# A change to a kernel

A Trainium2 kernel in raw Bass. Each change is traced through the code before it is run; then its result is given, and at the end why.

## The inputs

From the reference program:

~~~python
kernel_name = 'mk_gnn_resnorm_d1_gnn_r8_3a8f78'
_drawn_inputs = setup_inputs
def setup_inputs(seed: int=0):
    np.random.seed(seed)
    _w = jnp.asarray
    def _rec_inputs():
        import jax
        import jax.numpy as jnp
        _gk = jax.random.key(seed)
        x = -8.776e-05 + 1 * jax.random.normal(jax.random.fold_in(_gk, 1), (6250, 256), jnp.float32)
        _s = jax.random.randint(jax.random.fold_in(_gk, 2), (100000,), 0, 6250, jnp.int32)
        _d = jax.random.randint(jax.random.fold_in(_gk, 3), (100000,), 0, 6250, jnp.int32)
        _loop = jnp.arange(6250, dtype=jnp.int32)
        src = jnp.concatenate([_s, _d, _loop])
        dst = jnp.concatenate([_d, _s, _loop])
        _o = jnp.argsort(dst, stable=True)
        src = src[_o]
        dst = dst[_o]
        edge_type_16 = jax.random.randint(jax.random.fold_in(_gk, 12), (206250,), 0, 16, jnp.int32)
        edge_weight1 = jax.random.uniform(jax.random.fold_in(_gk, 13), (206250, 1), jnp.float32, 0.0, 0.999998)
        return (x, src, dst, edge_type_16, edge_weight1)
    x, src, dst, edge_type_16, edge_weight1 = _rec_inputs()
    def _L0_gnn_setup():
        import jax, jax.numpy as jnp
        import numpy as np
        N_NODES = 2500
        N_EDGES = 40000
        NUM_RELS = 16
        IN_FEAT = 256
        OUT_FEAT = 256
        key = jax.random.key(seed)
        k_h, k_w, k_n, k_s, k_d, k_r = jax.random.split(key, 6)
        h = jax.random.normal(k_h, (N_NODES, IN_FEAT), dtype=jnp.float32)
        weight = jax.random.normal(k_w, (NUM_RELS, IN_FEAT, OUT_FEAT), dtype=jnp.float32)
        norm = jax.random.uniform(k_n, (N_EDGES, 1), dtype=jnp.float32)
        src = jax.random.randint(k_s, (N_EDGES,), 0, N_NODES, dtype=jnp.int32)
        dst = jax.random.randint(k_d, (N_EDGES,), 0, N_NODES, dtype=jnp.int32)
        rel_type = jax.random.randint(k_r, (N_EDGES,), 0, NUM_RELS, dtype=jnp.int32)
        return {'h': h, 'weight': weight, 'norm': norm, 'src': src, 'dst': dst, 'rel_type': rel_type}
    _L0_gnn_all = _L0_gnn_setup()
    _L0_gnn_in = {k: v for k, v in _L0_gnn_all.items() if k in ('weight',)}
    del _L0_gnn_all
    return {'x': x, 'src': src, 'dst': dst, 'edge_type_16': edge_type_16, 'edge_weight1': edge_weight1, 'L0_gnn_weight': _L0_gnn_in['weight']}
def setup_inputs(seed=0):
    import zlib
    import numpy as np
    out = dict(_drawn_inputs(seed))
    spreads = {}
    factors = {}
    for name, (base, spread) in spreads.items():
        noise = np.random.default_rng([zlib.crc32(name.encode()), seed]).standard_normal(out[name].shape)
        drawn = base * np.exp(spread * noise) if base else spread * noise
        out[name] = jnp.asarray(drawn.astype(out[name].dtype))
    for name, factor in factors.items():
        out[name] = (out[name] * factor).astype(out[name].dtype)
    return out
~~~

## The kernel

This version passes the check below. Parts that the changes do not touch are left out, as marked.

~~~python
from contextlib import ExitStack
from itertools import count
from math import ceil, sqrt
import concourse.bass as bass
from concourse import mybir
ALU = mybir.AluOpType
ACT = mybir.ActivationFunctionType
AX_X = mybir.AxisListType.X
F32 = mybir.dt.float32
F32R = mybir.dt.float32r
I32 = mybir.dt.int32
P = 128
EPS = 1e-5
SB = 128
UNIT = 1
SPREAD = 3.9
def windows(nodes, edges):
    degree = edges / nodes
    sigma = sqrt(degree)
    tiles = ceil((degree * SB + SPREAD * sigma * sqrt(SB)) / P)
    spans = []
    for b in range(0, SB, UNIT):
        first = degree * b - SPREAD * sigma * sqrt(b)
        last = degree * (b + UNIT) + SPREAD * sigma * sqrt(b + UNIT)
        spans.append((max(0, int(first // P)), min(tiles - 1, int(last // P))))
    found = []
    for t in range(tiles):
        units = [b for b, (first, last) in enumerate(spans) if first <= t <= last]
        found.append((UNIT * units[0], UNIT * (units[-1] + 1)))
    return found
def build(nc, x, src, dst, rel, norm, weight, out):
    N, F = x.shape
    E = src.shape[0]
    R = weight.shape[0]
    KH = F // P
    NB = ceil(N / SB)
    LAST = N - (NB - 1) * SB
    WIN = windows(N, E)
    CT = len(WIN)
    CE = CT * P
    WMAX = max(end - first for first, end in WIN) * R
    GN = 512 // R
    GROUPS = SB // GN
    OPEN = 2
    RING = 15
    ROWS = 35
    BATCH = 5
    SROW = 330
    SROWS = E // SROW
    SP = 125
    SC = SROWS // SP
    TAIL = 2 * CE
    FIRST_AT, TOTAL_AT, HITS_AT = 64, 160, 192
    PAD_DST = 1 << 19
    assert NB % 2 == 1 and 2 * CT % ROWS == 0
    assert ROWS >= 2 * BATCH and CT % BATCH == 0 and GROUPS % OPEN == 0
    assert SROWS * SROW == E and SP * SC == SROWS and NB <= P and TAIL <= E
    group_tiles = []
    for g in range(GROUPS):
        hit = [t for t, (first, end) in enumerate(WIN) if first < (g + 1) * GN and end > g * GN]
        group_tiles.append((hit[0], hit[-1]))
    EVAC_LAG = 4
    SLOTS = 3
    CONVERT, TURN, COPY, KEYS, HITS, LATE = range(6)
    FIRST_PREPARE = (20, 21, 23, 25, 27, 31)
    SECOND_PREPARE = (1, 2, 4, 6, 8, 12)
    PREPARE = (16, 18, 22, 27, 29, 8)
    AHEAD = (2, 2, 2, 2, 2, 1)
    SEEK_ROW, SEEK_GATHER, SEEK_EDGE, SEEK_TURN, SEEK_TABLE = 2, 5, 10, 11, 13
    WEIGHTS_AT = {2 * n + 1: n for n in range(R)}
    WEIGHTS_BEFORE = 7
    OPTIONAL = (CT - 2, CT - 1)
    CONFIRM = 3
    PRODUCT_FROM = 4
    NORM_AT = 10
    products_after = []
    done_products = 0
    for t in range(CT):
        upto = 0 if t < PRODUCT_FROM else ceil(KH * R * (t - PRODUCT_FROM + 1) / (CT - PRODUCT_FROM))
        products_after.append(upto - done_products)
        done_products = upto
    LAST_PRODUCTS = [2 if PRODUCT_FROM <= t < PRODUCT_FROM + KH * R // 2 else 0 for t in range(CT)]
    DIRECT = 4
    ET = 125
    NT = E // ET
    NR = 125
    NN = N // NR
    assert NT * ET == E and NN * NR == N and KH * P == F and ET <= P
    acc = nc.dram_tensor("acc", [N, F], F32, kind="Internal").ap()
    tail = nc.dram_tensor("tail", [4, TAIL + CE], I32, kind="Internal").ap()
    norm_i = norm.rearrange("e a -> (e a)").bitcast(I32)
    with ExitStack() as ctx:
        def sb(name, shape, dt=F32):
            return ctx.enter_context(nc.sbuf_tensor(name, shape, dt))
        fast = ExitStack()
        def sbf(name, shape, dt=F32):
            return fast.enter_context(nc.sbuf_tensor(name, shape, dt))
        def sem(name):
            return ctx.enter_context(nc.semaphore(name))
# ... lines 100 to 119 left out
        raw_f = sb("raw_f", [CT, 3, P])
        meta = sb("meta", [P, SLOTS, 4, CT])
        idx = sb("idx", [P, SLOTS, CT], I32)
        key_a = sb("key_a", [P, CT])
        key = sb("key", [P, SLOTS, CT])
# ... lines 125 to 134 left out
        spread = sb("spread", [P, RING, WMAX])
# ... lines 136 to 148 left out
        a_hi = sbf("a_hi", [P, 2, KH, R, SB], F32R)
        a_lo = sbf("a_lo", [P, 2, KH, R, SB], F32R)
# ... lines 151 to 175 left out
        ps_a = ctx.enter_context(nc.psum_tensor("ps_a", [P, OPEN, KH, GN * R], F32))
        ps_m = ctx.enter_context(nc.psum_tensor("ps_m", [P, 512], F32))
        ps_i = ctx.enter_context(nc.psum_tensor("ps_i", [P, 512], F32))
        ps_z = ctx.enter_context(nc.psum_tensor("ps_z", [P, 2, 512], F32))
        ps_f = ps_m[:, 256:512]
        iota = ps_i[:, 0:WMAX]
# ... lines 182 to 222 left out
        keys_made = sem("keys_made")
        spreads_made = sem("spreads_made")
        tiles_summed = sem("tiles_summed")
        a_upper_made = sem("a_upper_made")
        products_made = sem("products_made")
        own_rows_in = sem("own_rows_in")
# ... lines 229 to 237 left out
        count_ended = sem("count_ended")
        rstd_made = sem("rstd_made")
        key_steps = sem("key_steps")
        window_bases_made = sem("window_bases_made")
        window_widths_made = sem("window_widths_made")
        columns_made = sem("columns_made")
        optional_rows_in = sem("optional_rows_in")
        optional_hits_ready = sem("optional_hits_ready")
        optional_hits_summed = sem("optional_hits_summed")
        w_upper_made = sem("w_upper_made")
        w_lower_made = sem("w_lower_made")
        a_lower_made = sem("a_lower_made")
        rows_in = [sem(f"rows_in{t}") for t in range(CT)]
        weights_in = [sem(f"weights_in{n}") for n in range(2)]
        block = ctx.enter_context(nc.Block())
        G = slice(0, ET)
        def wait(eng, s, b, per, more):
            if b * per + more > 0:
                eng.wait_ge(s, b * per + more)
        def blocks(eng, one):
            for k in range(NB + 2):
                one(k, k < NB, 1 <= k <= NB, 2 <= k)
        def rows_slot(b, t):
            return (b * CT + t) % ROWS
        def ring_slot(b, t):
            return (b * CT + t) % RING
        def fast_sync(sp):
            def load_edges(first, arrays):
                for a, v in enumerate(arrays):
                    sp.dma_start(raw[:, a, :], v[bass.ds(first, CE)].rearrange("(j p) -> j p", p=P)).then_inc(
                        edges_in, 16)
            def raw_left(b):
                sp.wait_ge(edges_converted, b)
                sp.wait_ge(edges_turned, b)
            def load_weights(n):
                if n >= 2:
                    sp.wait_ge(w_lower_made, n - 1)
                sp.dma_start(w_raw[:, n % 2, :, :], weight[n, :, :].rearrange("(k p) n -> p k n", p=P)).then_inc(
                    weights_in[n % 2], 16)
# ... lines 277 to 292 left out
            load_edges(sp.value_load(first_i[0:1, 2:3], min_val=0, max_val=E - CE), edges)
            for a, v in enumerate(edges):
                sp.dma_start(tail[a, 0:TAIL].rearrange("(p e) -> p e", p=64),
                             v[E - TAIL:E].rearrange("(p e) -> p e", p=64)).then_inc(tail_written, 16)
# ... lines 297 to 308 left out
            for b in range(NB - 4, NB):
# ... lines 310 to 316 left out
                sp.wait_ge(rows_normalised, b)
                rows_of = min(SB, N - b * SB)
                sp.dma_start(out[(b - 1) * SB:b * SB, :], z_out[:, :]).then_inc(rows_out, 16)
                sp.dma_start(xr[0:rows_of, :], x[b * SB:b * SB + rows_of, :]).then_inc(own_rows_in, 16)
# ... lines 321 to 323 left out
        def fast_pool(pool):
            pool.memset(ident[:, :], 0.0).then_inc(constants_made, 1)
            pool.iota(bound_row[:, :], [[SB, NB]], base=0, channel_multiplier=0,
                      allow_small_or_imprecise_dtypes=True).then_inc(constants_made, 1)
            pool.iota(bound_col[:, :], [[0, 1]], base=0, channel_multiplier=SB,
                      allow_small_or_imprecise_dtypes=True).then_inc(constants_made, 1)
            pool.wait_ge(constants_made, 3)
# ... lines 331 to 333 left out
            pool.memset(pad_i[:, 1, :], PAD_DST).then_inc(padding_made, 1)
            pool.iota(block_base[:, :], [[SB * R, NB + 1]], base=0, channel_multiplier=0,
                      allow_small_or_imprecise_dtypes=True).then_inc(constants_made, 1)
            pool.iota(col_iota[:, :], [[1, WMAX]], base=0, channel_multiplier=0,
                      allow_small_or_imprecise_dtypes=True).then_inc(constants_made, 1)
            for width, t0, t1 in runs([(end - first) * R for first, end in WIN]):
                pool.memset(win_width[:, t0:t1], float(width)).then_inc(window_widths_made, 1)
            gathered = [pool.alloc_register(f"gathered{t}") for t in OPTIONAL]
            def gather(b, t):
                index = direct_idx[:, t:t + 1] if b == 0 and t < DIRECT else idx[:, b % SLOTS, t:t + 1]
                pool.indirect_dma_start(rows[:, rows_slot(b, t), :], None, x,
                                        bass.IndirectOffsetOnAxis(ap=index, axis=0)).then_inc(
                                            rows_in[t], 16)
            def confirm():
                for t, arrived in zip(OPTIONAL, gathered):
                    pool.wait_ge(rows_in[t], arrived)
                pool.sem_inc(optional_rows_in, 1)
            def gather_block(b, sums, products, rows_):
                if not sums:
                    return
                for t in range(CT):
                    if b == 0 and t == 0:
                        pool.wait_ge(direct_idx_in, 16)
                    if t == (DIRECT if b == 0 else 0):
                        wait(pool, keys_made, b, 1, 1)
                    if t % BATCH == 0:
                        wait(pool, tiles_summed, b, CT, t + BATCH - ROWS)
                    if t == CONFIRM and b > 0:
                        confirm()
                    if b == 0:
                        if t == SEEK_GATHER:
                            pool.wait_ge(hit_row_made, 1)
                            pool.indirect_dma_start(hit_dst[0:NB, :], None, dst.rearrange("(r e) -> r e", e=SROW),
                                                    bass.IndirectOffsetOnAxis(ap=hit_row_i[0:NB, :], axis=0),
                                                    bounds_check=SROWS - 1, oob_is_err=False).then_inc(hit_row_in, 16)
                        gather(b, t)
                        if t in OPTIONAL:
                            pool.reg_mov(gathered[OPTIONAL.index(t)], 16)
                    elif t in OPTIONAL:
                        n = OPTIONAL.index(t)
                        if n == 0:
                            wait(pool, optional_hits_ready, b, 1, 0)
                        edges = pool.value_load(late_hits[0:1, b % SLOTS, n:n + 1], min_val=0, max_val=P)
                        with pool.If(edges > 0):
                            gather(b, t)
                            pool.reg_add(gathered[n], gathered[n], 16)
                    else:
                        gather(b, t)
            blocks(pool, gather_block)
            confirm()
        def fast_vector(dve):
            seek_step = count(1)
            def done(ins):
                ins.then_inc(seek_steps, 1)
                dve.wait_ge(seek_steps, next(seek_step))
            def seek_samples():
                dve.wait_ge(samples_in, 16)
                done(dve.tensor_copy(sample[0:SP, :], sample_i[0:SP, :]))
                for c in range(SC):
                    dve.tensor_scalar(below[0:SP, c, :], bound_row[0:SP, :], sample[0:SP, c:c + 1], None,
                                      ALU.is_gt).then_inc(samples_compared, 1)
            B = slice(0, NB)
            def seek_row():
                dve.wait_ge(samples_counted, 1)
                done(dve.tensor_scalar(hit_row[B, :], ps_f[B, 0:1], -1.0, 0.0, ALU.add, ALU.max))
                dve.tensor_copy(hit_row_i[B, :], hit_row[B, :]).then_inc(hit_row_made, 1)
            def seek_edge():
                dve.wait_ge(hit_row_in, 16)
                done(dve.tensor_scalar(hit_cmp[B, :], hit_dst[B, :], bound_col[B, :], None, ALU.is_lt))
                done(dve.reduce_sum(hit_cnt[B, :], hit_cmp[B, :], axis=AX_X))
                dve.scalar_tensor_tensor(out=first_edge[B, :], in0=hit_row[B, :], scalar=float(SROW),
                                         in1=hit_cnt[B, :], op0=ALU.mult, op1=ALU.add).then_inc(first_edge_made, 1)
            def seek_table():
                dve.wait_ge(first_edge_turned, 1)
                done(dve.tensor_scalar(first_row[0:1, 0:NB - 1], ps_f[0:1, FIRST_AT:FIRST_AT + NB - 1], float(E - CE),
                                       None, ALU.min))
                done(dve.tensor_scalar(first_row[0:1, NB - 1:NB], ps_f[0:1, FIRST_AT + NB - 1:FIRST_AT + NB],
                                       float(-(E - TAIL)), 0.0, ALU.add, ALU.max))
                dve.tensor_copy(first_i[0:1, :], first_row[0:1, :]).then_inc(first_edges_ready, 1)
            def keys(b):
                k = b % SLOTS
                wait(dve, edges_copied, b, 1, 1)
                m = meta[:, k, :, :]
                dve.tensor_copy(idx[:, k, :], m[:, 0, :]).then_inc(keys_made, 1)
                dve.scalar_tensor_tensor(out=key_a[:, :], in0=m[:, 1, :], scalar=float(R), in1=m[:, 2, :],
                                         op0=ALU.mult, op1=ALU.add).then_inc(key_steps, 1)
                wait(dve, key_steps, b, 5, 1)
                base = block_base[:, b:b + 1]
                dve.scalar_tensor_tensor(out=key[:, k, :], in0=key_a[:, :], scalar=base, in1=win_base[:, :],
                                         op0=ALU.subtract, op1=ALU.subtract).then_inc(key_steps, 1)
                wait(dve, key_steps, b, 5, 2)
                dve.tensor_tensor(key_in[:, :], key[:, k, :], win_width[:, :], ALU.is_lt).then_inc(key_steps, 1)
                wait(dve, key_steps, b, 5, 3)
                wait(dve, optional_hits_summed, b, 1, -1)
                dve.scalar_tensor_tensor(out=key_hit[:, :], in0=key[:, k, :], scalar=0.0, in1=key_in[:, :],
                                         op0=ALU.is_ge, op1=ALU.mult).then_inc(key_steps, 1)
                wait(dve, key_steps, b, 5, 4)
                dve.reduce_sum(hits[:, :], key_hit[:, :], axis=AX_X).then_inc(key_steps, 1)
                wait(dve, key_steps, b, 5, 5)
                dve.tensor_tensor(total[:, :], total[:, :], hits[:, :], ALU.add).then_inc(blocks_counted, 1)
            def convert_hits(b):
                wait(dve, optional_hits_summed, b, 1, 0)
                dve.tensor_copy(late_hits[0:1, b % SLOTS, :], ps_f[0:1, HITS_AT:HITS_AT + len(OPTIONAL)]).then_inc(
                    optional_hits_ready, 1)
            def normalise(b):
# ... lines 439 to 442 left out
                dve.tensor_tensor(z[:, :], z_own[:, :], ps_z[:, b % 2, F:2 * F], ALU.add).then_inc(residual_added, 1)
                wait(dve, residual_added, b, 1, -1)
                dve.bn_stats(z_stat[:, :], z[:, :]).then_inc(variance_steps, 1)
                wait(dve, variance_steps, b, 2, -3)
                dve.bn_aggr(z_mv[:, :], z_stat[:, :]).then_inc(variance_steps, 1)
                wait(dve, deviation_made, b, 1, -1)
                dve.reciprocal(z_rstd[:, :], z_std[:, :]).then_inc(rstd_made, 1)
                wait(dve, rstd_made, b, 1, -1)
                wait(dve, rows_out, b, 16, -32)
                dve.tensor_scalar(z_out[:, :], z[:, :], z_mv[:, 0:1], z_rstd[:, :],
                                  ALU.subtract, ALU.mult).then_inc(rows_normalised, 1)
            def lower_part(b, g):
                for h in range(KH):
                    wait(dve, a_upper_made, b, GROUPS * KH, KH * g + h + 1)
                    at_g = slice(g * GN, (g + 1) * GN)
                    dve.tensor_tensor(a_lo[:, b % 2, h, :, at_g],
                                      ps_a[:, g % OPEN, h, :].rearrange("p (n r) -> p r n", r=R),
                                      a_hi[:, b % 2, h, :, at_g].bitcast(F32), ALU.subtract).then_inc(
                                          a_lower_made, 1)
            def tile_block(b, sums, products, rows_):
                for t in range(CT):
                    if sums:
                        slot = ring_slot(b, t)
                        if not products and t in WEIGHTS_AT:
                            n = WEIGHTS_AT[t]
                            dve.wait_ge(w_upper_made, n + 1)
                            dve.tensor_tensor(w_parts[:, n, :, 1, :], w_raw[:, n % 2, :, :],
                                              w_parts[:, n, :, 0, :].bitcast(F32), ALU.subtract).then_inc(w_lower_made, 1)
                        for ahead in prepared(b, t, KEYS):
                            keys(ahead)
                        for ahead in prepared(b, t, LATE):
                            convert_hits(ahead)
                        if not products and t in seek:
                            seek[t]()
                        first, end = WIN[t]
                        wait(dve, tiles_summed, b, CT, t + 1 - RING)
                        dve.tensor_scalar(spread[:, slot, 0:(end - first) * R], iota[:, 0:(end - first) * R],
                                          key[:, b % SLOTS, t:t + 1], meta[:, b % SLOTS, 3, t:t + 1],
                                          ALU.is_equal, ALU.mult).then_inc(spreads_made, 1)
                    for g in range(GROUPS):
                        due = group_tiles[g][1] + EVAC_LAG + 1
                        if sums and t == due:
                            lower_part(b, g)
                        if products and t == due - CT:
                            lower_part(b - 1, g)
                    if rows_ and t == NORM_AT:
                        normalise(b)
            for base, t0, t1 in runs([first * R for first, _ in WIN]):
                dve.memset(win_base[:, t0:t1], float(base)).then_inc(window_bases_made, 1)
            dve.memset(total[:, :], 0.0).then_inc(window_bases_made, 1)
            dve.memset(ones[:, :], 1.0).then_inc(columns_made, 1)
            dve.memset(eps_col[:, :], EPS).then_inc(columns_made, 1)
            dve.wait_ge(window_bases_made, len(runs([first for first, _ in WIN])) + 1)
            dve.wait_ge(window_widths_made, len(runs([end - first for first, end in WIN])))
            dve.wait_ge(constants_made, 6)
            dve.tensor_copy(iota, col_iota[:, :]).then_inc(columns_made, 1)
            keys(0)
            dve.wait_ge(columns_made, 3)
            seek_samples()
            seek = {SEEK_ROW: seek_row, SEEK_EDGE: seek_edge, SEEK_TABLE: seek_table}
            blocks(dve, tile_block)
            dve.wait_ge(blocks_counted, NB + 1)
            dve.sem_inc(count_ended, 1)
            dve.wait_ge(flag_steps, 1)
            dve.tensor_scalar(flag_f[:, :], ps_f[0:1, TOTAL_AT:TOTAL_AT + 1], float(E), None,
                              ALU.not_equal).then_inc(flag_steps, 1)
            dve.wait_ge(flag_steps, 2)
            dve.tensor_copy(flag_i[:, :], flag_f[:, :]).then_inc(flag_steps, 1)
        def runs(values):
            starts = [n for n, v in enumerate(values) if n == 0 or v != values[n - 1]]
            return [(values[n], n, m) for n, m in zip(starts, starts[1:] + [len(values)])]
        def prepared(b, t, step):
            if b == 0:
                return [1] if t == FIRST_PREPARE[step] else []
            found = [2] if b == 1 and t == SECOND_PREPARE[step] else []
            if t == PREPARE[step] and 3 <= b + AHEAD[step] <= NB:
                found.append(b + AHEAD[step])
            return found
        def fast_scalar(act):
            def convert_edges(b):
                wait(act, edges_in, b, 64, 64)
                wait(act, edges_turned, b, 1, 0)
                act.activation(raw_f[:, :, :], raw[:, 0:3, :], ACT.Copy).then_inc(edges_converted, 1)
            def copy_edges(b):
                k = b % SLOTS
                wait(act, edges_turned, b, 1, 1)
                wait(act, spreads_made, b, CT, -2 * CT)
                act.activation(meta[:, k, :, :], ps_m[:, 0:4 * CT].rearrange("p (a t) -> p a t", a=4),
                               ACT.Copy).then_inc(edges_copied, 1)
            def evacuate(b, g):
                wait(act, tiles_summed, b, CT, group_tiles[g][1] + 1)
                if g == 0:
                    wait(act, products_made, b, 1, -1)
                for h in range(KH):
                    act.activation(a_hi[:, b % 2, h, :, g * GN:(g + 1) * GN],
                                   ps_a[:, g % OPEN, h, :].rearrange("p (n r) -> p r n", r=R),
                                   ACT.Copy).then_inc(a_upper_made, 1)
            def tile_block(b, sums, products, rows_):
                for t in range(CT):
                    if sums:
                        if not products and t in WEIGHTS_AT:
                            n = WEIGHTS_AT[t]
                            act.wait_ge(weights_in[n % 2], 16 * (n // 2 + 1))
                            act.activation(w_parts[:, n, :, 0, :], w_raw[:, n % 2, :, :], ACT.Copy).then_inc(
                                w_upper_made, 1)
                        for ahead in prepared(b, t, CONVERT):
                            convert_edges(ahead)
                        for ahead in prepared(b, t, COPY):
                            copy_edges(ahead)
                    for g in range(GROUPS):
                        due = group_tiles[g][1] + EVAC_LAG
                        if sums and t == due:
                            evacuate(b, g)
                        if products and t == due - CT:
                            evacuate(b - 1, g)
                    if rows_ and t == NORM_AT:
                        if b == 2:
                            act.wait_ge(columns_made, 2)
                        wait(act, variance_steps, b, 2, -2)
                        act.activation(z_std[:, :], z_mv[:, 1:2], ACT.Sqrt, bias=eps_col[:, :]).then_inc(
                            deviation_made, 1)
            convert_edges(0)
            copy_edges(0)
            blocks(act, tile_block)
        def fast_tensor(pe):
            def seek_count():
                pe.wait_ge(columns_made, 2)
                pe.wait_ge(edges_copied, 1)
                pe.wait_ge(samples_compared, SC)
                for c in range(SC):
                    ins = pe.matmul(ps_f[0:NB, 0:1], below[0:SP, c, :], ones[0:SP, :], start=c == 0,
                                    stop=c == SC - 1)
                ins.then_inc(samples_counted, 1)
            def seek_turn():
                pe.wait_ge(first_edge_made, 1)
                pe.transpose(ps_f[0:1, FIRST_AT:FIRST_AT + NB], first_edge[0:NB, :], ident[0:NB, 0:NB]).then_inc(
                    first_edge_turned, 1)
            def sum_hits(b):
                wait(pe, key_steps, b, 5, 4)
                wait(pe, optional_hits_ready, b, 1, -1)
                pe.matmul(ps_f[0:1, HITS_AT:HITS_AT + len(OPTIONAL)], ones[:, :],
                          key_hit[:, OPTIONAL[0]:OPTIONAL[-1] + 1], start=True, stop=True).then_inc(optional_hits_summed, 1)
            def turn_edges(b):
                wait(pe, edges_converted, b, 1, 1)
                wait(pe, edges_copied, b, 1, 0)
                if b == 1:
                    pe.wait_ge(first_edges_ready, 1)
                wait(pe, optional_hits_ready, b, 1, -1)
                for a in range(4):
                    v = raw_f[:, a, :] if a < 3 else raw[:, a, :].bitcast(F32)
                    ins = pe.transpose(ps_m[:, a * CT:(a + 1) * CT], v, ident[0:CT, 0:CT])
                ins.then_inc(edges_turned, 1)
            def product(b, n):
                r, h = n // KH, n % KH
                if n == 0:
                    if b == 1:
                        pe.wait_ge(w_lower_made, R)
                    wait(pe, a_lower_made, b, GROUPS * KH, 0)
                    wait(pe, residual_added, b, 1, -2)
                zk, ak = ps_z[:, (b + 1) % 2, :], (b + 1) % 2
                pe.matmul(zk, a_hi[:, ak, h, r, :], w_parts[:, r, h, :, :].rearrange("p a f -> p (a f)"),
                          start=n == 0, stop=False, skip_group_check=True)
                ins = pe.matmul(zk[:, 0:F], a_lo[:, ak, h, r, :], w_parts[:, r, h, 0, :],
                                start=False, stop=n == KH * R - 1, skip_group_check=True)
                if n == KH * R - 1:
                    ins.then_inc(products_made, 1)
            def tile_block(b, sums, products, rows_):
                n = 0
                for t in range(CT):
                    if sums:
                        slot = ring_slot(b, t)
                        for ahead in prepared(b, t, TURN):
                            turn_edges(ahead)
                        for ahead in prepared(b, t, HITS):
                            sum_hits(ahead)
                        if t == SEEK_TURN and not products:
                            seek_turn()
                        wait(pe, spreads_made, b, CT, t + 1)
                        if t in OPTIONAL:
                            wait(pe, optional_rows_in, b, 1, 1)
                        else:
                            wait(pe, rows_in[t], b, 16, 16)
                        first, end = WIN[t]
                        groups = [g for g in range(GROUPS) if first < (g + 1) * GN and end > g * GN]
                        for h in range(KH):
                            for g in groups:
                                if group_tiles[g][0] == t:
                                    wait(pe, a_lower_made, b, GROUPS * KH, KH * (g - OPEN) + h + 1)
                            for g in groups:
                                begin, stop = max(first, g * GN), min(end, (g + 1) * GN)
                                ins = pe.matmul(
                                    ps_a[:, g % OPEN, h, (begin - g * GN) * R:(stop - g * GN) * R],
                                    rows[:, rows_slot(b, t), h * P:(h + 1) * P],
                                    spread[:, slot, (begin - first) * R:(stop - first) * R],
                                    start=group_tiles[g][0] == t, stop=False, skip_group_check=True)
                        ins.then_inc(tiles_summed, 1)
                    if products:
                        for _ in range((LAST_PRODUCTS if b == NB - 1 else products_after)[t]):
                            product(b, n)
                            n += 1
            pe.wait_ge(constants_made, 4)
            turn_edges(0)
            seek_count()
            blocks(pe, tile_block)
            pe.wait_ge(count_ended, 1)
            pe.matmul(ps_f[0:1, TOTAL_AT:TOTAL_AT + 1], total[:, :], ones[:, :], start=True, stop=True).then_inc(
                flag_steps, 1)
        def uncounted(eng):
            eng.wait_ge(flag_steps, 3)
            return eng.value_load(flag_i[0:1, 0:1], min_val=0, max_val=1)
        def general_sync(sp):
            sp.dma_start(acc, x).then_inc(acc_filled, 16)
# ... lines 655 to 674 left out
        def general_pool(pool):
            pool.memset(earlier[:, :], 1.0).then_inc(constants_made, 1)
            pool.iota(rel_iota[:, :], [[1, R]], base=0, channel_multiplier=0,
                      allow_small_or_imprecise_dtypes=True).then_inc(constants_made, 1)
            pool.wait_ge(constants_made, 8)
# ... lines 680 to 685 left out
            with pool.Fori(0, NT) as i:
                pool.wait_ge(tile_edges_in, i * 64 + 64)
                pool.sem_inc(ticks, 1)
                pool.indirect_dma_start(g_rows[G, :], None, x, bass.IndirectOffsetOnAxis(ap=g_src[G, :], axis=0),
                                        bounds_check=last_row, oob_is_err=False).then_inc(src_rows_in, 16)
                pool.indirect_dma_start(g_cur[G, :], None, acc, bass.IndirectOffsetOnAxis(ap=g_dst[G, :], axis=0),
# ... lines 692 to 698 left out
        def general_vector(dve):
            dve.wait_ge(constants_made, 9)
            with dve.Fori(0, NT) as i:
                c = i * 11
                def done(ins):
                    ins.then_inc(general_steps, 1)
                dve.wait_ge(tile_edges_in, i * 64 + 64)
                done(dve.tensor_copy(g_dstf[G, :], g_dst[G, :]))
# ... lines 707 to 723 left out
                for r in range(R):
                    dve.wait_ge(relation_multiplied, i * R + r + 1)
                    if r == 0:
                        dve.tensor_scalar(g_y[G, :], ps_r[G, r % 2, 0:F], g_mask[G, r:r + 1], None,
                                          ALU.mult).then_inc(relation_added, 1)
                    else:
                        dve.wait_ge(relation_added, i * R + r)
                        dve.scalar_tensor_tensor(out=g_y[G, :], in0=ps_r[G, r % 2, 0:F], scalar=g_mask[G, r:r + 1],
                                                 in1=g_y[G, :], op0=ALU.mult, op1=ALU.add).then_inc(relation_added, 1)
                dve.wait_ge(sums_made, i + 1)
                dve.wait_ge(dst_rows_in, i * 16 + 16)
# ... lines 735 to 737 left out
            L = slice(0, NR)
            with dve.Fori(0, NN) as t:
# ... lines 740 to 750 left out
                dve.tensor_scalar(n_out[L, :], g_rows[L, :], n_mv[L, 0:1], n_rstd[L, :],
                                  ALU.subtract, ALU.mult).then_inc(general_steps, 1)
                dve.wait_ge(general_steps, c + 4)
                dve.sem_inc(norm_rows_made, 1)
        def general_scalar(act):
            with act.Fori(0, NT) as i:
                act.wait_ge(messages_turned, i * 3 + 2)
                act.activation(g_msgT[:, :, 0:ET], ps_t[:, :, 0:ET], ACT.Copy).then_inc(messages_copied, 1)
            with act.Fori(0, NN) as t:
                act.wait_ge(norm_variance_made, t + 1)
                act.activation(n_std[0:NR, :], n_mv[0:NR, 1:2], ACT.Sqrt, bias=eps_col[0:NR, :]).then_inc(
                    norm_deviation_made, 1)
        def general_tensor(pe):
            pe.wait_ge(general_weights_in, 16)
            with pe.Fori(0, NT) as i:
# ... lines 766 to 771 left out
                for r in range(R):
                    if r >= 2:
                        pe.wait_ge(relation_added, i * R + r - 1)
                    for k in range(KH):
                        ins = pe.matmul(ps_r[G, r % 2, 0:F], g_msgT[:, k, 0:ET], w_sb[:, r, k, :],
                                        start=k == 0, stop=k == KH - 1)
                    ins.then_inc(relation_multiplied, 1)
                pe.wait_ge(relation_added, i * R + R)
                pe.matmul(ps_s[G, :], g_eq[G, 0:ET], g_y[G, :], start=True, stop=True).then_inc(sums_made, 1)
        @block.sync
        def _(sp):
            fast_sync(sp)
            with sp.If(uncounted(sp) == 1):
                general_sync(sp)
        @block.gpsimd
        def _(pool):
            fast_pool(pool)
            with pool.If(uncounted(pool) == 1):
                general_pool(pool)
        @block.vector
        def _(dve):
            fast_vector(dve)
            with dve.If(uncounted(dve) == 1):
                general_vector(dve)
        @block.scalar
        def _(act):
            fast_scalar(act)
            with act.If(uncounted(act) == 1):
                general_scalar(act)
        @block.tensor
        def _(pe):
            fast_tensor(pe)
            with pe.If(uncounted(pe) == 1):
                general_tensor(pe)
_INS = ["x", "src", "dst", "edge_type_16", "edge_weight1", "L0_gnn_weight"]
def kernel(**inputs):
# ... lines 808 to 812 left out
    for name in _INS:
        a = np.ascontiguousarray(inputs[name])
        arrays[f"in_{name}"] = a
        args.append(nc.dram_tensor(f"in_{name}", a.shape, mybir.dt.from_np(a.dtype), kind="ExternalInput").ap())
    out = nc.dram_tensor("out", inputs["x"].shape, F32, kind="ExternalOutput").ap()
# ... lines 818 to 820 left out
~~~

## The check

Each version is built for the chip and then run in the instruction-level simulator with its race detector on. The run must end, and the outputs must be finite and agree with the reference within bounds. A version can fail by a data race, a semaphore race, a deadlock, NaN or inf, wrong values, a read of memory that it has not written, or a refusal by the build. The simulator fills memory that was never written with NaN and refuses most reads of bytes that still belong to an earlier tile.

## Change 1, to the kernel above

~~~diff
--- before.py
+++ after.py
@@ -44,7 +44,8 @@
     OPEN = 2
     RING = 15
     ROWS = 35
-    BATCH = 5
+    BATCH_ENDS = (4, 9, 13, 17, 22, 26, 30, 34)
+    BATCHES = len(BATCH_ENDS)
     SROW = 330
     SROWS = E // SROW
     SP = 125
@@ -52,8 +53,8 @@
     TAIL = 2 * CE
     FIRST_AT, TOTAL_AT, HITS_AT = 64, 160, 192
     PAD_DST = 1 << 19
-    assert NB % 2 == 1 and 2 * CT % ROWS == 0
-    assert ROWS >= 2 * BATCH and CT % BATCH == 0 and GROUPS % OPEN == 0
+    assert NB % 2 == 1 and ROWS == CT
+    assert BATCH_ENDS[-1] == CT - 1 and GROUPS % OPEN == 0
     assert SROWS * SROW == E and SP * SC == SROWS and NB <= P and TAIL <= E
     group_tiles = []
     for g in range(GROUPS):
@@ -66,7 +67,7 @@
     SECOND_PREPARE = (1, 2, 4, 6, 8, 12)
     PREPARE = (16, 18, 22, 27, 29, 8)
     AHEAD = (2, 2, 2, 2, 2, 1)
-    SEEK_ROW, SEEK_GATHER, SEEK_EDGE, SEEK_TURN, SEEK_TABLE = 2, 5, 10, 11, 13
+    SEEK_ROW, SEEK_GATHER, SEEK_EDGE, SEEK_TURN, SEEK_TABLE = 2, 5, 10, 10, 13
     WEIGHTS_AT = {2 * n + 1: n for n in range(R)}
     WEIGHTS_BEFORE = 7
     OPTIONAL = (CT - 2, CT - 1)
@@ -247,7 +248,8 @@
         w_upper_made = sem("w_upper_made")
         w_lower_made = sem("w_lower_made")
         a_lower_made = sem("a_lower_made")
-        rows_in = [sem(f"rows_in{t}") for t in range(CT)]
+        batch_in = [sem(f"batch_in{i}") for i in range(BATCHES)]
+        late_in = [sem(f"late_in{t}") for t in OPTIONAL]
         weights_in = [sem(f"weights_in{n}") for n in range(2)]
         block = ctx.enter_context(nc.Block())
         G = slice(0, ET)
@@ -257,6 +259,12 @@
         def blocks(eng, one):
             for k in range(NB + 2):
                 one(k, k < NB, 1 <= k <= NB, 2 <= k)
+        def batch_of(t):
+            return next(i for i, end in enumerate(BATCH_ENDS) if t <= end)
+        def batch_at(t):
+            return next((i for i, end in enumerate(BATCH_ENDS) if t == (BATCH_ENDS[i - 1] + 1 if i else 0)), None)
+        def through(t):
+            return batch_of(t) + 1 if t >= 0 else batch_of(t + CT) + 1 - BATCHES
         def rows_slot(b, t):
             return (b * CT + t) % ROWS
         def ring_slot(b, t):
@@ -343,10 +351,10 @@
                 index = direct_idx[:, t:t + 1] if b == 0 and t < DIRECT else idx[:, b % SLOTS, t:t + 1]
                 pool.indirect_dma_start(rows[:, rows_slot(b, t), :], None, x,
                                         bass.IndirectOffsetOnAxis(ap=index, axis=0)).then_inc(
-                                            rows_in[t], 16)
+                                            late_in[OPTIONAL.index(t)] if t in OPTIONAL else batch_in[batch_of(t)], 16)
             def confirm():
-                for t, arrived in zip(OPTIONAL, gathered):
-                    pool.wait_ge(rows_in[t], arrived)
+                for s, arrived in zip(late_in, gathered):
+                    pool.wait_ge(s, arrived)
                 pool.sem_inc(optional_rows_in, 1)
             def gather_block(b, sums, products, rows_):
                 if not sums:
@@ -356,8 +364,8 @@
                         pool.wait_ge(direct_idx_in, 16)
                     if t == (DIRECT if b == 0 else 0):
                         wait(pool, keys_made, b, 1, 1)
-                    if t % BATCH == 0:
-                        wait(pool, tiles_summed, b, CT, t + BATCH - ROWS)
+                    if batch_at(t) is not None:
+                        wait(pool, tiles_summed, b, BATCHES, batch_at(t) + 1 - BATCHES)
                     if t == CONFIRM and b > 0:
                         confirm()
                     if b == 0:
@@ -452,13 +460,12 @@
                 dve.tensor_scalar(z_out[:, :], z[:, :], z_mv[:, 0:1], z_rstd[:, :],
                                   ALU.subtract, ALU.mult).then_inc(rows_normalised, 1)
             def lower_part(b, g):
-                for h in range(KH):
-                    wait(dve, a_upper_made, b, GROUPS * KH, KH * g + h + 1)
-                    at_g = slice(g * GN, (g + 1) * GN)
-                    dve.tensor_tensor(a_lo[:, b % 2, h, :, at_g],
-                                      ps_a[:, g % OPEN, h, :].rearrange("p (n r) -> p r n", r=R),
-                                      a_hi[:, b % 2, h, :, at_g].bitcast(F32), ALU.subtract).then_inc(
-                                          a_lower_made, 1)
+                wait(dve, a_upper_made, b, GROUPS, g + 1)
+                at_g = slice(g * GN, (g + 1) * GN)
+                dve.tensor_tensor(a_lo[:, b % 2, :, :, at_g],
+                                  ps_a[:, g % OPEN, :, :].rearrange("p k (n r) -> p k r n", r=R),
+                                  a_hi[:, b % 2, :, :, at_g].bitcast(F32), ALU.subtract).then_inc(
+                                      a_lower_made, 1)
             def tile_block(b, sums, products, rows_):
                 for t in range(CT):
                     if sums:
@@ -475,10 +482,13 @@
                         if not products and t in seek:
                             seek[t]()
                         first, end = WIN[t]
-                        wait(dve, tiles_summed, b, CT, t + 1 - RING)
-                        dve.tensor_scalar(spread[:, slot, 0:(end - first) * R], iota[:, 0:(end - first) * R],
-                                          key[:, b % SLOTS, t:t + 1], meta[:, b % SLOTS, 3, t:t + 1],
-                                          ALU.is_equal, ALU.mult).then_inc(spreads_made, 1)
+                        if batch_at(t) is not None:
+                            wait(dve, tiles_summed, b, BATCHES, through(BATCH_ENDS[batch_of(t)] - RING))
+                        ins = dve.tensor_scalar(spread[:, slot, 0:(end - first) * R], iota[:, 0:(end - first) * R],
+                                                key[:, b % SLOTS, t:t + 1], meta[:, b % SLOTS, 3, t:t + 1],
+                                                ALU.is_equal, ALU.mult)
+                        if t in BATCH_ENDS:
+                            ins.then_inc(spreads_made, 1)
                     for g in range(GROUPS):
                         due = group_tiles[g][1] + EVAC_LAG + 1
                         if sums and t == due:
@@ -526,17 +536,16 @@
             def copy_edges(b):
                 k = b % SLOTS
                 wait(act, edges_turned, b, 1, 1)
-                wait(act, spreads_made, b, CT, -2 * CT)
+                wait(act, spreads_made, b, BATCHES, -2 * BATCHES)
                 act.activation(meta[:, k, :, :], ps_m[:, 0:4 * CT].rearrange("p (a t) -> p a t", a=4),
                                ACT.Copy).then_inc(edges_copied, 1)
             def evacuate(b, g):
-                wait(act, tiles_summed, b, CT, group_tiles[g][1] + 1)
+                wait(act, tiles_summed, b, BATCHES, through(group_tiles[g][1]))
                 if g == 0:
                     wait(act, products_made, b, 1, -1)
-                for h in range(KH):
-                    act.activation(a_hi[:, b % 2, h, :, g * GN:(g + 1) * GN],
-                                   ps_a[:, g % OPEN, h, :].rearrange("p (n r) -> p r n", r=R),
-                                   ACT.Copy).then_inc(a_upper_made, 1)
+                act.activation(a_hi[:, b % 2, :, :, g * GN:(g + 1) * GN],
+                               ps_a[:, g % OPEN, :, :].rearrange("p k (n r) -> p k r n", r=R),
+                               ACT.Copy).then_inc(a_upper_made, 1)
             def tile_block(b, sums, products, rows_):
                 for t in range(CT):
                     if sums:
@@ -597,7 +606,7 @@
                 if n == 0:
                     if b == 1:
                         pe.wait_ge(w_lower_made, R)
-                    wait(pe, a_lower_made, b, GROUPS * KH, 0)
+                    wait(pe, a_lower_made, b, GROUPS, 0)
                     wait(pe, residual_added, b, 1, -2)
                 zk, ak = ps_z[:, (b + 1) % 2, :], (b + 1) % 2
                 pe.matmul(zk, a_hi[:, ak, h, r, :], w_parts[:, r, h, :, :].rearrange("p a f -> p (a f)"),
@@ -617,17 +626,19 @@
                             sum_hits(ahead)
                         if t == SEEK_TURN and not products:
                             seek_turn()
-                        wait(pe, spreads_made, b, CT, t + 1)
-                        if t in OPTIONAL:
+                        i = batch_at(t)
+                        if i is not None:
+                            wait(pe, spreads_made, b, BATCHES, i + 1)
+                            sure = 16 * (min(BATCH_ENDS[i] + 1, OPTIONAL[0]) - t)
+                            wait(pe, batch_in[i], b, sure, sure)
+                        if t == OPTIONAL[0]:
                             wait(pe, optional_rows_in, b, 1, 1)
-                        else:
-                            wait(pe, rows_in[t], b, 16, 16)
                         first, end = WIN[t]
                         groups = [g for g in range(GROUPS) if first < (g + 1) * GN and end > g * GN]
+                        for g in groups:
+                            if group_tiles[g][0] == t:
+                                wait(pe, a_lower_made, b, GROUPS, g - OPEN + 1)
                         for h in range(KH):
-                            for g in groups:
-                                if group_tiles[g][0] == t:
-                                    wait(pe, a_lower_made, b, GROUPS * KH, KH * (g - OPEN) + h + 1)
                             for g in groups:
                                 begin, stop = max(first, g * GN), min(end, (g + 1) * GN)
                                 ins = pe.matmul(
@@ -635,7 +646,8 @@
                                     rows[:, rows_slot(b, t), h * P:(h + 1) * P],
                                     spread[:, slot, (begin - first) * R:(stop - first) * R],
                                     start=group_tiles[g][0] == t, stop=False, skip_group_check=True)
-                        ins.then_inc(tiles_summed, 1)
+                        if t in BATCH_ENDS:
+                            ins.then_inc(tiles_summed, 1)
                     if products:
                         for _ in range((LAST_PRODUCTS if b == NB - 1 else products_after)[t]):
                             product(b, n)
~~~

### Trace

1. Hunks in order.
 - `BATCH` becomes `BATCH_ENDS`, 8 uneven batches; the asserts now want `ROWS == CT`.
 - `SEEK_TURN` goes from 11 to 10.
 - 35 `rows_in` semaphores become 8 `batch_in` and 2 `late_in`.
 - Helpers `batch_of`, `batch_at` and `through` are added.
 - Pool: gather increments, `confirm` and the slot wait on `tiles_summed` change.
 - Vector: `lower_part` covers both halves in one instruction; the spread wait and `spreads_made` go per batch.
 - Scalar: `copy_edges` wait, `evacuate` wait, one `activation` over both `ps_a` halves.
 - Tensor: product wait, row and spread waits at batch start, `a_lower_made` wait hoisted out of `h`, `tiles_summed` per batch.

2. Constants. N=6250 and E=206250, so degree is 33 and SPREAD·sigma is 22.404. Tiles = ceil((4224+253.5)/128) = ceil(34.98) = 35 = CT = ROWS. NB=49, GN=32, GROUPS=4, KH=2. The batches are 0-4, 5-9, 10-13, 14-17, 18-22, 23-26, 27-30, 31-34. Both asserts hold (34 = CT-1).

3. Group ranges. First tile: 33·32g − 22.404·sqrt(32g) gives 0, 929.3, 1932.8, 2948.5, that is tiles 0, 7, 15, 23. Last tile: 1182.7, 2291.2, 3387.5 give 9, 17, 26, and the last group ends at 34. Each last tile is a batch end.

4. Does the rows slot wait still protect the slot? `rows_slot` is (35b+t)%35 = t. Pool waits for `tiles_summed >= 8b + i + 1 - 8`, which is 8(b-1)+i+1: batch i of the previous block. For b=1, i=0 that is 1; for b=48, i=7 it is 384. Exactly the previous reader of those slots.

5. Spread ring, 15 slots. The wait uses e-15 for batch end e: 4→-11→tile 24→batch 5→-2; 9→-6→29→-1; 13→-2→33→0; 17→2→1; 22→7→2; 26→11→3; 30→15→4; 34→19→5. Each value covers the tile 15 before the batch's last, hence those before the rest too. Vector's batch i needs TensorE's batch i-3 while TensorE's batch i needs vector's batch i. There is no cycle there.

6. Can the shared `batch_in[i]` be met by wrong increments? Batch 0 has 5 gathers, so `sure` is 80; batch 2 gives 64; batch 7 gives 16·(min(35,33)-31) = 32, since tiles 33 and 34 go to `late_in`. The wait is (b+1)·sure, the whole sum issued so far. Block b+1's batch i gathers go out only after `tiles_summed` for block b's batch i, which follows the TensorE wait. The Trainium skill's DMA page warns that with two DMAs in flight on one semaphore a wait for one DMA's share of the count can pass before that DMA has fully landed; this wait is for the full count.

7. Optional tiles. TensorE at t=33 waits for `optional_rows_in >= b+1`, and t=34 follows in order. The increment is pool's `confirm` at t=3 of block b+1, behind `tiles_summed >= 8b+1` only, so TensorE at batch 7 is not needed for it. `confirm` waits on the same per-tile counts as before, from `late_in`.

8. Deadlock through the seeking chain in block 0? Vector's `seek_table` at t=13 precedes spread 13, which alone raises `spreads_made` to 3. TensorE waits for 3 at t=10. With `seek_turn` at t=10, placed before that wait, it runs first: it needs `first_edge_made` from vector t=10, which needs pool's t=5 gather, which needs `hit_row_made` from vector t=2. None of these need batch 2. Then `turn_edges(1)` at t=21 finds `first_edges_ready`. Bank `ps_m` stays ordered by `first_edge_made` and `first_edge_turned`.

9. Prepare steps against batch waits. Block 0: TensorE turns at 21, scalar copies at 23, vector keys at 25, TensorE hits at 27 before its batch 6 wait, vector converts at 31. TensorE at 23 needs vector through 26, whose `keys(1)` needs the turn at 21, already issued. Block 1: turn 2, copy 4, keys 6, hits 8, late 12; TensorE at t=5 needs vector through 9, which needs the turn at 2. TensorE at t=10 needs vector through 13, whose t=12 conversion needs hits at 8. Steady: turn 18, copy 22, keys 27, hits 29; TensorE's t=27 wait needs `keys`, which needs the turn at 18. All run forward.

10. Could `a_lower_made` close a cycle inside a batch? Group 2 starts at 15 (batch 3) and needs 4b+1: `lower_part(b,0)` at vector t=9+5=14, after scalar's evacuation at 13, which needs batch 1 only. Group 3 starts at 23 and needs lower part 1 at t=22, evacuated after batch 3 (through 17). Group 0 needs 4b-1: lower part 2 of the previous block, t=31. Group 1 at t=7 needs 4b: group 3 of the previous block, vector t=39-35=4, scalar t=3 after `tiles_summed` 8b. The awaited batch is always before TensorE's own.

11. Products after t=4 wait for 4b, met at vector t=4 after the spread that ended batch 0. At b=49 the wait is 196 = 4·49, and evacuation of (48,3) happens at t=3 of that block with `products` true. `evacuate(b,0)` still waits for `products_made >= b-1`, so `a_hi[b%2]` and `a_lo[b%2]` are free.

12. PSUM banks. `ps_a[:, g%2]` holds two 2 KiB banks, one per half. Scalar reads both, then increments once; vector waits for 4b+g+1, so the two no longer touch a bank together. TensorE returns to those banks for group g+2 only after `a_lower_made` covers g. The other pair is in use meanwhile.

13. Are the wider operands legal? The free dims are k=2, r=16, n=32, three dims and 1024 elements. The Trainium skill's advanced page states that trn2 reads several PSUM banks in one instruction, and its Vector operands page gives tensor_tensor three 3-D patterns, with partitions held apart. Output is in SBUF and only one input is PSUM. Shapes agree on both sides.

14. Removed vector increments: spreads 0-3 are covered by the one on spread 4. The vector queue is strict FIFO and the op with the increment starts only after the earlier pipe empties, so its completion follows theirs. TensorE matmuls complete in program order, so `tiles_summed` on the last matmul of a batch covers all.

15. `copy_edges(b)` waits for `spreads_made >= 8b-16`, all spreads of block b-3, the prior user of `meta[:, b%3]`. For b=3 that is 8, block 0 complete. `idx[:, 0]` rewritten by `keys(3)` at block 1, t=27 follows vector's `tiles_summed >= 11`, and TensorE had waited for all of block 0's gathers.

16. Parts of `fast_sync` and `normalise` are left out; nothing printed there uses a rescaled counter. The riskiest new access is the batched spread write, closed by `through(BATCH_ENDS[batch_of(t)] - RING)`, with the seeking chain closed by `SEEK_TURN` 10. No fault was found, so the forecast is a pass; the residual risk is in the sparser increments on the vector engine.

Verdict before the run: it passes the check (chance of passing: 88 in 100).

### Result

The version passed the check. It also gave the right result on a Trainium2 chip.

## Why change 1 passed

A near version deadlocked:

~~~text
DeadlockException: Deadlock detected!
simulate(): machine quiescent with 20 timeline(s) still parked — deadlock:
  core 0 I-12636: parked on SemWait { wait: SyncWait { sync_type: semaphore, id: 175, ant_name: Some("weights_in1"), wait_mode: sem_ge_imm, wait_value: Some(64), wait_reg: None }, receive_overhead_ns: 8 }
  core 0 I-1286: parked on SemWait { wait: SyncWait { sync_type: semaphore, id: 137, ant_name: Some("keys_made"), wait_mode: sem_ge_imm, wait_value: Some(2), wait_reg: None }, receive_overhead_ns: 8 }
[cut]
~~~

From that version to this one:

~~~diff
--- before.py
+++ after.py
@@ -68,5 +68,5 @@
     PREPARE = (16, 18, 22, 27, 29, 8)
     AHEAD = (2, 2, 2, 2, 2, 1)
-    SEEK_ROW, SEEK_GATHER, SEEK_EDGE, SEEK_TURN, SEEK_TABLE = 2, 5, 10, 11, 13
+    SEEK_ROW, SEEK_GATHER, SEEK_EDGE, SEEK_TURN, SEEK_TABLE = 2, 5, 10, 10, 13
     WEIGHTS_AT = {2 * n + 1: n for n in range(R)}
     WEIGHTS_BEFORE = 7
~~~

The tightest place is the edge-seeking chain in block 0. `spreads_made` now rises only at batch ends, so TensorE at t=10 waits for 3, which vector signals with spread 13. Before spread 13, vector's t=13 step runs `seek_table`, which waits for `first_edge_turned`. That increment comes from TensorE's `seek_turn`.

With `SEEK_TURN` 10, `seek_turn()` stands ahead of the batch wait in the same step. It needs only `first_edge_made`, from vector t=10, so the chain runs forward.

With 11, TensorE waits at t=10 for spread 13, and vector waits at t=13 for a turn due at t=11: a cycle. The original kernel also had 11, but waited per tile. Reaching t=11 needed only spreads 0 to 10.

The message shows victims, not the pair. `weights_in1` at 64 is scalar's wait for n=7 at t=15; likely that load follows the `first_edges_ready` wait in left-out `fast_sync` lines. `keys_made` at 2 is Pool at block 1, t=0; vector's `keys(1)` at t=25 was never reached. Both fit vector stuck at t=13; the TensorE and vector lines are likely among those cut.

The deciding rule comes from the code: a wait moved to a batch start must not need work that depends on a later step of the waiting engine.

The trace in hindsight. Step 8 decided it, following spread 13, `seek_table` and the placement of `seek_turn` before the t=10 wait; the near run confirms it.

Step 14 is false in "starts only after the earlier pipe empties": the Trainium skill's Vector page says a next op that is not held starts earlier, and that the DRAIN is no data-visibility fence. These spreads share start quadrants. The race detector's pass and the right chip result give no sign of harm, but prove no general rule.

Step 13 partly guesses: the operands page names `s3s3d3_tt`, not `tensor_tensor`, and says nothing of ScalarE's dimension limit. The build and chip run settle that these operands are accepted.

Step 16 touches left-out lines without resting on them. Step 7 is too narrow in "only": Pool at block b+1, t=0 also waits for `keys_made >= b+2`; the `keys(b+1)` that meets it comes no later than vector t=25 of block b, so its conclusion stands. Step 12 errs in "no longer": the old per-half increments and waits already kept scalar and vector off one bank. The recounted numbers in steps 2 to 7, 9 to 12 and 15 hold.

To carry over. When per-tile waits and increments are merged into batches, check every side handshake inside each batch: the consumer's part must be issued before its batch-start wait if the producer needs it before the batch-end increment.
